# A change to a kernel

A Trainium2 kernel in raw Bass. Each change is traced through the code before it is run; then its result is given, and at the end why.

## The inputs

The reference program's inputs, by name, type and shape:

~~~text
x: float32 [8, 256, 512]
ctx_2048: float32 [8, 256, 512]
mask_Bx1x2048_bf1: bool [8, 1, 512]
mask_1x1xSxS2_fc1: float32 [1, 1, 256, 256]
mask_Bx1xSxS2_ff1: float32 [8, 1, 256, 256]
L0_xattn_Wq: float32 [256, 256]
L0_xattn_bq: float32 [256]
L0_xattn_Wk: float32 [256, 256]
L0_xattn_bk: float32 [256]
L0_xattn_Wv: float32 [256, 256]
L0_xattn_bv: float32 [256]
L1_xattn_ln1_s: float32 [512]
L1_xattn_ln1_b: float32 [512]
L1_xattn_w_qkv: float32 [512, 1536]
L1_xattn_b_qkv: float32 [1536]
L1_xattn_w_ao: float32 [512, 512]
L1_xattn_b_ao: float32 [512]
L1_xattn_ln2_s: float32 [512]
L1_xattn_ln2_b: float32 [512]
L1_xattn_w_q: float32 [512, 512]
L1_xattn_b_q: float32 [512]
L1_xattn_w_kv: float32 [512, 1024]
L1_xattn_b_kv: float32 [1024]
L1_xattn_w_co: float32 [512, 512]
L1_xattn_b_co: float32 [512]
L1_xattn_ln3_s: float32 [512]
L1_xattn_ln3_b: float32 [512]
L1_xattn_w1: float32 [512, 2048]
L1_xattn_b1: float32 [2048]
L1_xattn_w2: float32 [2048, 512]
L1_xattn_b2: float32 [512]
~~~

## The kernel

This version passes the check below. Parts that the changes do not touch are left out, as marked.

~~~python
from contextlib import ExitStack
import numpy as np
import concourse.bass as bass
from concourse import mybir
F32 = mybir.dt.float32
F32R = mybir.dt.float32r
U8 = mybir.dt.uint8
I32 = mybir.dt.int32
ALU = mybir.AluOpType
ACT = mybir.ActivationFunctionType
AX = mybir.AxisListType.X
P = 128
NB = 8
S = 256
D = 512
NH = 16
SB = S // P
DC = D // P
HG = 4
NG = NH // HG
# ... lines 21 to 30 left out
DMA = 16
NEG_LO, IS_LOW, ONE_AT, FAR_AT, FAR_OFF = range(5)
class Count:
    def __init__(self, sem, per, before=0):
        self.sem, self.per, self.before = sem, per, before
# ... lines 36 to 44 left out
        self.sem, self.n, self.base = sem, 0, 0
# ... lines 46 to 69 left out
        linked(eng.scalar_tensor_tensor(out=u, in0=u, scalar=-0.5, in1=var, op0=ALU.mult, op1=ALU.mult))
        linked(eng.scalar_tensor_tensor(out=var if part == 3 else y, in0=u, scalar=1.5, in1=y, op0=ALU.add, op1=ALU.mult))
def layer0(nc, d, g):
# ... lines 73 to 95 left out
    with ExitStack() as ctx:
        def sb(name, shape, dt=F32):
            return ctx.enter_context(nc.sbuf_tensor(name, shape, dt))
        def sem(name):
            return g["whole"].enter_context(nc.semaphore("l0_" + name))
# ... lines 101 to 108 left out
        with nc.sbuf_tensor("w_lo0", [P, SB, 2 * D + S], F32R) as w_lo0:
# ... lines 110 to 127 left out
        nmax = sb("nmax", [P, 2, DC, HG])
        wide = sb("wide", [P, DC, P], F32R)
        v = sb("v", [P, DC, NH, 4 * HD0])
# ... lines 131 to 134 left out
        x_hi, x_lo, c_hi, c_lo, w_hi0 = (g[name + "0"] for name in ("x_hi", "x_lo", "c_hi", "c_lo", "w_hi"))
# ... lines 136 to 148 left out
        s_ch, s_cl = sem("c_hi"), sem("c_lo")
# ... lines 150 to 197 left out
        def made(eng, name, n):
            eng.wait_ge(s_item, number[(name, n)] + 1)
# ... lines 200 to 203 left out
        g["gates"] = {
            "loads": [(s_big, 5 * DMA)],
            "q weights": [(s_wself[0], DMA)],
            "k weights": [(s_wself[1], DMA)],
            "v weights": [(s_wself[2], DMA)],
# ... lines 209 to 218 left out
    def sync(eng, lead):
        def load(b):
            eng.dma_start(c_in[:, b % 2, :, :], d["ctx"][b].rearrange("(h p) t -> p h t", p=P)).then_inc(s_load[b % 2], DMA)
# ... lines 222 to 237 left out
        eng.dma_start(c_in[:, 0, :, :], d["ctx"][0].rearrange("(h p) t -> p h t", p=P)).then_inc(s_first_c, DMA)
# ... lines 239 to 249 left out
        for dst, src in ((g["gb"][:], d["gb"]), (g["b_feat"][:], d["b_feat"]), (g["b1"][:], d["b1"]),
                         (g["b_self"][:], d["b_row"][:, 0:2, :]),
# ... lines 252 to 266 left out
        for w in range(2, GROUPS + 3):
# ... lines 268 to 275 left out
            if w % NG == 3 and b + 3 < NB:
                made(eng, "k", w)
# ... lines 278 to 280 left out
            if w == GROUPS - 2:
                made(eng, "k", GROUPS - 1)
# ... lines 283 to 286 left out
    def tensor(eng, lead):
        def item(name, n, parts=(0, 1)):
# ... lines 289 to 299 left out
            if name in "qk":
# ... lines 301 to 308 left out
                else:
                    k = "qk".index(name)
                    rests, src = ((s_xl, (x_hi, x_lo)), (s_cl, (c_hi, c_lo)))[k]
# ... lines 312 to 319 left out
            elif name == "v":
# ... lines 321 to 324 left out
                for t in range(DC):
# ... lines 326 to 328 left out
            else:
                eng.wait_ge(s_wide, n + 1)
                eng.matmul(bank, ident_r[:], q2[:, n % 2, :], start=True, stop=False)
                for j in range(DC):
                    mm = eng.matmul(bank[:, P * j:P * (j + 1)], wide[:, j, :], ident_r[:], start=False,
                                    stop=(j == DC - 1))
            if 1 in parts:
                mm.then_inc(s_item, 1)
        def scores(N, half):
            n, j, p = N // 8, N % 4, N % 8 // 4
            for i in range(2):
                r = rows_of(2 * p + i)
                lhsT, rhs = (q1, k1) if half == 0 else (q2, k2)
                slot = n % RING if half == 0 else n % 2
                mm = eng.matmul(ps[:, SC + 2 * (N % 2) + i, :], lhsT[r, slot, P * j:P * (j + 1)], rhs[r, n % RING, :],
                                start=(half == 0), stop=(half == 1))
            if half:
                mm.then_inc(s_score, 1)
        def turned(M, half):
            n, c, p = M // 8, M % 4, M % 8 // 4
            for i in range(2):
                r = rows_of(2 * p + i)
                lhsT, rhs = (k1, q1) if half == 0 else (k2, q2m)
                slot = n % RING if half == 0 else n % 2
                mm = eng.matmul(ps[:, ST + i, :], lhsT[r, n % RING, P * c:P * (c + 1)], rhs[r, slot, :],
                                start=(half == 0), stop=(half == 1))
            if half:
                mm.then_inc(s_st, 1)
        def weighted(M):
# ... lines 358 to 364 left out
            for k in range(2):
                mm = eng.matmul(ps[2 * QD * k:2 * QD * (k + 1), VB, :], v[:, c, HG * G + 2 * p + k, :],
                                prob[:, M % PROBS, k, :], start=(c == 0), stop=(c == DC - 1))
# ... lines 368 to 407 left out
    def vector(eng, lead):
        links = Links(s_link)
        links.start(0)
        def low_weights(k, c):
            if c == 0:
                made(eng, "qk"[k], NG - 1)
# ... lines 414 to 419 left out
        def low_context(b, c):
            eng.wait_ge(s_ch, b)
            eng.tensor_tensor(c_lo[:, c, :], c_in[:, b % 2, c, :], c_hi[:, c, :].bitcast(F32), ALU.subtract)\
# ... lines 423 to 444 left out
        def spread_maxima(n):
            eng.wait_ge(s_max, 8 * n + 8)
            if n:
                made(eng, "turn", n - 1)
# ... lines 449 to 454 left out
        def values(n):
            b, hf = n // 2, n % 2
            made(eng, "v", n)
            if b:
                eng.wait_ge(s_pv, 8 * (NG * (b - 1) + 2 * hf + 2))
            half = slice(NH // 2 * hf, NH // 2 * (hf + 1))
            eng.tensor_tensor(v[:, :, half, 0:HD0],
                              ps[:, MB, :].rearrange("p (c h e) -> p c h e", c=DC, e=HD0),
                              bv0[:, P * hf:P * (hf + 1)].rearrange("p (h e) -> p h e", e=HD0)[:, None, :, :]
                              .broadcast_to([P, DC, NH // 2, HD0]), ALU.add).then_inc(s_free, 1)
        def masked_x(b, h):
            if h == 0:
                made(eng, "q", NG * b + NG - 1)
# ... lines 468 to 596 left out
    def scalar(eng, lead):
# ... lines 598 to 602 left out
        def masks(b):
# ... lines 604 to 606 left out
            eng.activation(mask[b % 3][:], m_in[:, b, :], ACT.Copy).then_inc(s_mask, 1)
# ... lines 608 to 612 left out
        def high_k(n):
            made(eng, "k", n)
# ... lines 615 to 618 left out
        def take_q(n):
            made(eng, "q", n)
# ... lines 621 to 624 left out
            G = n % NG
# ... lines 626 to 629 left out
        def second_q(n):
            taken(eng, "q", n)
            if n >= 2:
                made(eng, "turn", n - 2)
            eng.activation(q2[:, n % 2, :], raw_q[:], ACT.Identity, bias=row[:, ONE_AT:ONE_AT + 1],
                           scale=row[:, IS_LOW:IS_LOW + 1]).then_inc(s_q2, 1)
        def take_turn(n):
            made(eng, "turn", n)
            if n >= 2:
                eng.wait_ge(s_st, 8 * (n - 2) + 8)
            eng.activation(q2m[:, n % 2, :], ps[:, MB, :], ACT.Copy).then_inc(s_free, 1)
        def take_values(n):
# ... lines 642 to 644 left out
            eng.activation(v_out[:, n % OUTS, :], ps[:, VB, :], ACT.Copy).then_inc(s_vout, 1)
        def high_x(b):
            arrived(eng, b)
            made(eng, "q", NG * b - 1)
            eng.activation(x_hi[:], X[:, b, :, :], ACT.Copy).then_inc(s_xh, 1)
        def high_context(b):
            made(eng, "k", NG * b - 1)
            eng.activation(c_hi[:], c_in[:, b % 2, :, :], ACT.Copy).then_inc(s_ch, 1)
        def high_weights(k, c):
            eng.activation(w_terms[k][0][:, c, :], w0[:, c, D * k:D * (k + 1)], ACT.Copy).then_inc(s_wh, 1)
# ... lines 655 to 708 left out
    def gpsimd(eng):
        def squares(n):
            taken(eng, "v", n)
            half = slice(NH // 2 * (n % 2), NH // 2 * (n % 2 + 1))
            vv = v[:, :, half, 0:HD0]
            eng.tensor_tensor(v[:, :, half, HD0:2 * HD0], vv, vv, ALU.mult).then_inc(s_sq, 1)
# ... lines 715 to 757 left out
        finish_variance(LAST - 1)
        finish_x(LAST - 1, 0)
        finish_x(LAST - 1, 1)
    return {"sync": sync, "tensor": tensor, "vector": vector, "scalar": scalar, "gpsimd": gpsimd}
def attention(nc, d, g):
    STEPS, UNITS, RUNS = 16, 8, 2 * NB
    X, ident, moments, rstd, ps = g["X"], g["ident"], g["moments"], g["rstd"], g["ps"]
    SC, PT, OB, IB, TB = 0, 2, 4, 7, 6
    SCALE = float(HD1) ** -0.5
    AHEAD = [("q", 0), ("k", 0), ("q", 1), ("k", 1), ("v", 0), ("v", 1)]
    ROLES = ("q", "k", "v", "out")
    TERMS = ((0, 0), (0, 1), (1, 0))
    def item_at(run, m):
        if m == 1 and 0 < run < RUNS:
            return ("k", 1, run)
        if m in (3, 5) and run:
            return ("out", m // 5, run - 1)
        at = {7: ("q", 0), 9: ("k", 0), 11: ("v", 0), 13: ("v", 1), 15: ("q", 1)}
        if m in at and run + 1 < RUNS:
            return at[m] + (run + 1,)
        return None
    G0 = NB * NG
    LOTS = [(None, (0, 0, 5)), (3, (0, 5, 7)), (5, (0, 7, 8), (1, 0, 4)), (9, (1, 4, 8))]
    FIRST = {2: ((2, 0),), 3: ((2, 1),), 4: ((2, 2),), 5: ((2, 3),), 13: ((3, 0),), 14: ((3, 1),), 15: ((3, 2), (3, 3))}
    CROSS = {3: ((0, 0),), 4: ((0, 1), (0, 2)), 5: ((0, 3),), 6: ((1, 0), (1, 1)), 7: ((1, 2), (1, 3)), 8: ((2, 0), (2, 1)),
             9: ((2, 2), (2, 3))}
    LATER = {9: ((3, 0),), 10: ((3, 1),), 11: ((3, 2),), 12: ((3, 3),)}
    def pieces_at(run, m):
        of = {0: FIRST, NB - 1: CROSS, NB: LATER}.get(run, {})
        return [(1 if run else 0, role, c) for role, c in of.get(m, ())]
    items = [x + (0,) for x in AHEAD] + [item_at(run, m) for run in range(RUNS + 1) for m in range(STEPS)
                                         if (run < RUNS or m in (3, 5)) and item_at(run, m)]
    number = {x: n for n, x in enumerate(items)}
    with ExitStack() as ctx:
        def sb(name, shape, dt=F32):
            return ctx.enter_context(nc.sbuf_tensor("at_" + name, shape, dt))
        def sem(name):
            return g["whole"].enter_context(nc.semaphore("at_" + name))
        c_hi = sb("c_hi", [P, DC, S], F32R)
        with nc.sbuf_tensor("at_c_raw", [P, DC, S], F32) as c_raw:
            pass
        c_lo = sb("c_lo", [P, DC, S], F32R)
        wo_hi = sb("wo_hi", [P, DC, D], F32R)
        b_cross = sb("b_cross", [P, 2, D])
        mask_cross = sb("mask_cross", [P, SB, S])
        h_hi = sb("h_hi", [P, NG, S], F32R)
        h_lo = sb("h_lo", [P, NG, S], F32R)
        xn = sb("xn", [P, SB, D])
        low = sb("low", [P, 2, 2, S], F32R)
        high = sb("high", [P, 2, 2, S], F32R)
        v = sb("v", [P, 2, SB, D])
        off = sb("off", [P, SB, S])
        stacks = {(name, n): sb(f"{name}_stack{n}", [3 * QD, HG, 2, S], F32R) for n in range(2) for name in "qk"}
        w_hi = [sb(f"w{name}_hi", [P, DC, D], F32R) for name in ROLES[:3]]
        with nc.sbuf_tensor("at_wo_raw", [P, DC, D], F32) as wo_raw:
            pass
        wo_lo = sb("wo_lo", [P, DC, D], F32R)
        x_hi = sb("x_hi", [P, DC, S], F32R)
        x_lo = sb("x_lo", [P, DC, S], F32R)
        t = sb("t", [P, 2, 2, S])
        nmax = sb("nmax", [P, 4, 2])
        prob = sb("prob", [P, 2, 2, S])
        probT = sb("probT", [P, 2, HG, SB, P])
        z = sb("z", [P, 2, SB, HG])
        rz = sb("rz", [P, SB, HG])
        rz_cols = sb("rz_cols", [P, SB, HG, QD])
        rz_wide = sb("rz_wide", [P, S])
        h_raw = sb("h_raw", [P, 2, S])
        six, guess = g["six"], g["guess"]
        masks, b_rows = (g["mask_self"], mask_cross), (g["b_self"], b_cross)
        s_rows = sem("rows")
        s_wo = sem("wo")
        s_w = [sem(f"w_{name}") for name in ROLES]
# ... lines 831 to 837 stand in the diff
        s_xlo = sem("x_lo")
        s_chi = sem("c_hi")
        s_clo = sem("c_lo")
        s_hhi = sem("h_hi")
        s_hlo = sem("h_lo")
        s_item = sem("item")
        s_free = sem("free")
        s_hi = sem("hi")
        s_lo = sem("lo")
        s_stack = {(name, n): sem(f"stack_{name}{n}") for name in "qk" for n in range(2)}
        s_third = {(name, n): sem(f"third_{name}{n}") for name in "qk" for n in range(2)}
        s_off = sem("off")
        s_score = sem("score")
        s_t = sem("t")
        s_max = sem("max")
        s_exp = sem("exp")
        s_turn = sem("turn")
        s_cpv = sem("cpv")
        s_cpa = sem("cpa")
        s_pv = sem("pv")
        s_rz = sem("rz")
        s_cols = sem("cols")
        s_sums = sem("sums")
        s_taken = sem("taken")
        s_norm = sem("norm")
        s_part = sem("part")
        s_link = sem("link")
        def gate(eng, name):
            for last, value in g["gates"][name]:
                eng.wait_ge(last, value)
        def weights(k, role):
            if role == 3:
                return (wo_hi, wo_lo, wo_raw)[k][:]
# ... lines 871 to 876 stand in the diff
            return v[:, 1, c // 2, S * (c % 2):S * (c % 2 + 1)]
        def made(eng, *x):
            eng.wait_ge(s_item, number[x] + 1)
        def taken(eng, *x):
            eng.wait_ge(s_free, number[x] + 1)
        def copied(eng, run, m):
            eng.wait_ge(s_cpv, 4 * run + m // 4 + 1)
            eng.wait_ge(s_cpa, 12 * run + m - m // 4)
        def stack(eng, run, name, n, parts):
            k = 0 if name == "q" else 1
            eng.wait_ge(s_lo, 4 * run + 2 * n + k + 1)
            dst, done = stacks[name, n], (s_third if parts == (2,) else s_stack)[name, n]
            if run == 0:
                gate(eng, "turned scores" if n else "turned but one")
            for a in parts:
                src = ((high, low, high) if name == "q" else (high, high, low))[a]
                for h in range(HG):
                    eng.dma_start(dst[QD * a:QD * (a + 1), h, :, :].bitcast(F32),
                                  src[QD * h:QD * (h + 1), k, :, :].bitcast(F32)).then_inc(done, DMA)
        def stacked(eng, run, name, n):
            eng.wait_ge(s_stack[name, n], 2 * HG * DMA * (run + 1))
            eng.wait_ge(s_third[name, n], HG * DMA * (run + 1))
    def sync(eng):
        def load_mask(b):
# ... lines 901 to 907 stand in the diff
                stack(eng, 0, *at[w, after], (0, 1))
        def runs():
            eng.dma_start(wo_raw[:], d["wo_self"]).then_inc(s_wo, DMA)
            for run in range(1, RUNS):
                if run == 6:
                    gate(eng, "finished")
                    eng.wait_ge(s_max, 5 * STEPS + 4)
# ... lines 915 to 923 stand in the diff
                if NB <= run < RUNS - 1:
                    eng.wait_ge(s_max, STEPS * run)
                    load_mask(run - NB + 1)
        return lead, runs
    def tensor(eng):
        def scores(run, m):
            T, j, p = m // 4, m // 2 % 2, m % 2
            if m % 8 == 0:
                for name in "qk":
                    stacked(eng, run, name, m // 8)
            for i in range(2):
                q, k = (stacks[name, T // 2][:, 2 * p + i, T % 2, :] for name in "qk")
                mm = eng.matmul(ps[:, SC + p, S * i:S * (i + 1)], q[:, P * j:P * (j + 1)], k, start=True, stop=True)
            mm.then_inc(s_score, 1)
        def turn(run, m):
            if m >= 2:
                copied(eng, run, m - 2)
            elif run:
                copied(eng, run - 1, STEPS - 1)
            for i in range(2):
                for c in range(SB):
                    k = SB * i + c
                    mm = eng.transpose(ps[:, PT + m % 2, P * k:P * (k + 1)], prob[:, m % 2, i, P * c:P * (c + 1)],
                                       ident[:])
            mm.then_inc(s_turn, 1)
        def pv(run, u):
            T, j = u // 2, u % 2
            copied(eng, run, 2 * u + 1)
            if u == 0:
                taken(eng, "v", 1, run)
            if j == 0 and (run or T >= 2):
                eng.wait_ge(s_norm, NG * run + T - 1)
            for c in range(SB):
                for k in range(HG):
                    mm = eng.matmul(ps[QD * k:QD * (k + 1), OB + T % 2, P * j:P * (j + 1)],
                                    v[:, run % 2, c, QD * (HG * T + k):QD * (HG * T + k + 1)], probT[:, u % 2, k, c, :],
                                    start=(c == 0), stop=(c == SB - 1))
            mm.then_inc(s_pv, 1)
        def item(name, n, run, parts=(0, 1)):
            at = number[name, n, run]
            if 0 in parts and at:
                eng.wait_ge(s_free, at)
            bank = ps[:, IB, :]
            role, layer = ROLES.index(name), run // NB
            if n == 0 and 0 in parts:
                if run in ((0, NB) if name == "out" else (1, NB)):
                    eng.wait_ge(s_wlo, 4 * (4 * layer + role) + 4)
                if name == "out":
                    eng.wait_ge(s_hlo, NG * run + 2)
                if name == "q":
                    eng.wait_ge(s_x if run == 0 else s_xlo, 2 if run == 0 else 2 * run)
                if name == "k" and run >= NB:
                    eng.wait_ge(s_clo, 2 * (run - NB) + 2)
            if name == "out":
                if n == 0 and 1 in parts:
                    eng.wait_ge(s_hlo, NG * run + 4)
                src = (h_hi, h_lo)
            else:
                src = (x_hi, x_lo) if name == "q" or run < NB else (c_hi, c_lo)
            w = weights(0, role), weights(1, role), weights(2, role)
            whole = run == 0 and name != "out"
            if name in "qk":
                for T in parts:
                    out, col = bank[:, S * T:S * (T + 1)], slice(P * (2 * n + T), P * (2 * n + T + 1))
                    for c in range(DC):
                        if whole:
                            mm = eng.matmul(out, w[2][:, c, col], first_x(c),
                                            start=(c == 0), stop=(c == DC - 1))
                            continue
                        for k, (a, z_) in enumerate(TERMS):
                            mm = eng.matmul(out, w[a][:, c, col], src[z_][:, c, :],
                                            start=(c == 0 and k == 0), stop=(c == DC - 1 and k == 2))
            else:
                for c in range(DC // 2 * parts[0], DC // 2 * (parts[-1] + 1)):
                    rows = slice(P * n, P * (n + 1))
                    if whole:
                        mm = eng.matmul(bank, first_x(c)[:, rows], w[2][:, c, :],
                                        start=(c == 0), stop=(c == DC - 1))
                        continue
                    for k, (z_, a) in enumerate(TERMS):
                        mm = eng.matmul(bank, src[z_][:, c, rows], w[a][:, c, :],
                                        start=(c == 0 and k == 0), stop=(c == DC - 1 and k == 2))
# ... lines 1006 to 1020 left out
        def turn_sums(run, T):
            if T == 0 and run + 1 < RUNS:
# ... lines 1023 to 1030 left out
        def lead(w, s, after):
# ... lines 1032 to 1038 left out
            if step == 0:
                gate(eng, "q weights")
            if step == 3:
                gate(eng, "last turn")
                gate(eng, "k weights")
            if step == 9:
                gate(eng, "v weights")
# ... lines 1046 to 1049 left out
        def runs():
# ... lines 1051 to 1053 left out
            for run in range(RUNS):
                for m in range(STEPS):
# ... lines 1056 to 1058 left out
                    elif run + 1 < RUNS:
# ... lines 1060 to 1070 left out
                    if m in (1, 3) and run + 1 < RUNS:
                        if m == 1 and run:
                            eng.wait_ge(s_taken, NG * run)
                        turn_x(run + 1, m // 2)
                pv(run, UNITS - 1)
            turn_sums(RUNS - 1, NG - 1)
            item("out", 0, RUNS - 1)
            item("out", 1, RUNS - 1)
        return lead, runs
    def vector(eng):
        links = Links(s_link)
        links.start(0)
        def mask_off(n):
            eng.tensor_scalar(off[:], masks[n % 2][:], 1.0, -OFF, ALU.subtract, ALU.mult).then_inc(s_off, 1)
            eng.wait_ge(s_off, n + 1)
        def mask_of(run):
            return 0 if run < NB else (run - NB + 1) % 2
        def maxima(run, m):
            i, j, at = m % 2, m // 2 % 2, STEPS * run + m
            eng.wait_ge(s_score, at + 1)
            eng.scalar_tensor_tensor(out=t[:, i, :, :], in0=ps[:, SC + i, :].rearrange("p (h k) -> p h k", h=2), scalar=-SCALE,
                                     in1=masks[mask_of(run)][:, j, :][:, None, :].broadcast_to([P, 2, S]),
                                     op0=ALU.mult, op1=ALU.mult).then_inc(s_t, 1)
            eng.wait_ge(s_t, at + 1)
            for k in range(2):
                ins = eng.tensor_tensor_reduce(t[:, i, k, :], t[:, i, k, :], off[:, j, :], 1.0, NEVER,
                                               ALU.add, ALU.min, nmax[:, m % 4, k:k + 1])
            ins.then_inc(s_max, 1)
        def variances(n):
            for layer, first, last in LOTS[n][1:]:
                eng.tensor_scalar(rstd[:, layer, first:last, :], moments[:, first:last, :, 1], EPS, None, ALU.add)\
                   .then_inc(links.sem, 1)
                eng.wait_ge(links.sem, links.after())
            inverse_roots(n, 0)
        def inverse_roots(n, part):
            lot = LOTS[n][1:]
            at = slice(SB * (NB * lot[0][0] + lot[0][1]), SB * (NB * lot[-1][0] + lot[-1][2]))
            size = at.stop - at.start
            inverse_root_step(eng, links, part, rstd[:].rearrange("p n b s -> p (n b s)")[:, at], guess[:, 0, 0:size],
                              guess[:, 1, 0:size])
        def layer_norm(run):
            b = run % NB
            for s in range(SB):
                eng.tensor_scalar(xn[:, s, :], X[:, b, s, :], moments[:, b, s, 0:1],
                                  rstd[:, run // NB, b, s:s + 1], ALU.subtract, ALU.mult).then_inc(s_xn, 1)
        def high_parts(run, name, n):
            k = 0 if name == "q" else 1
            taken(eng, name, n, run)
            eng.tensor_copy(high[:, k, :, :], low[:, k, :, :].bitcast(F32)).then_inc(s_hi, 1)
        def values(run, n):
            made(eng, "v", n, run)
            if run >= 2:
                eng.wait_ge(s_pv, UNITS * (run - 1))
            if (run, n) == (NB, 0):
                eng.wait_ge(s_rows, DMA)
            eng.tensor_tensor(v[:, run % 2, n, :], ps[:, IB, :], b_rows[run // NB][:, 0, :], ALU.add)\
               .then_inc(s_free, 1)
        def residual(run, s):
            made(eng, "out", s, run)
            rows = X[:, run % NB, s, :]
            eng.tensor_tensor(rows, ps[:, IB, :], rows, ALU.add).then_inc(s_free, 1)
            taken(eng, "out", s, run)
            eng.tensor_tensor(rows, rows, b_rows[run // NB][:, 1, :], ALU.add).then_inc(s_part, 1)
        def statistics(run, s):
            eng.wait_ge(s_part, 2 * run + s + 1)
            eng.bn_stats(six[:], X[:, run % NB, s, :]).then_inc(links.sem, 1)
            eng.wait_ge(links.sem, links.after())
            eng.bn_aggr(moments[:, run % NB, s, :], six[:]).then_inc(links.sem, 1)
            eng.wait_ge(links.sem, links.after())
        def low_x(run, n):
            eng.wait_ge(s_x, 2 * run + n + 1)
            half = slice(2 * n, 2 * n + 2)
            eng.tensor_tensor(x_lo[:, half, :], xn[:, :, S * n:S * (n + 1)], x_hi[:, half, :].bitcast(F32),
                              ALU.subtract).then_inc(s_xlo, 1)
# ... lines 1145 to 1151 stand in the diff
            eng.wait_ge(s_pv, UNITS * run + 2 * G + 2)
            if NG * run + G >= 2:
                eng.wait_ge(s_hlo, NG * run + G - 1)
            eng.tensor_tensor(h_raw[:, G % 2, :], ps[:, OB + G % 2, 0:S], rz_wide[:], ALU.mult).then_inc(s_norm, 1)
        def low_heads(run, G):
            eng.wait_ge(s_hhi, NG * run + G + 1)
            eng.tensor_tensor(h_lo[:, G, :], h_raw[:, G % 2, :], h_hi[:, G, :].bitcast(F32),
                              ALU.subtract).then_inc(s_hlo, 1)
        def low_weights(layer, role, c):
            if layer == 0 and c == 0 and role < 3:
                made(eng, ROLES[role], 1, 0)
            eng.wait_ge(s_whi, 4 * (4 * layer + role) + c + 1)
            eng.tensor_tensor(weights(1, role)[:, c, :], weights(2, role)[:, c, :],
                              weights(0, role)[:, c, :].bitcast(F32), ALU.subtract).then_inc(s_wlo, 1)
        def lead(w, s):
            step = 8 * (w - G0) + s
            if step == -47:
                variances(0)
            if step in (-46, -41, -40):
                inverse_roots(0, (-46, -41, -40).index(step) + 1)
            if step == -6:
                layer_norm(0)
            if step == 2:
                high_parts(0, "q", 0)
            if step == 3:
                gate(eng, "loads")
                mask_off(0)
            if step == 5:
                high_parts(0, "k", 0)
            if step == 8:
                high_parts(0, "q", 1)
            if step == 9:
                eng.wait_ge(s_turned, 2)
                layer_norm(1)
            if step == 10:
                high_parts(0, "k", 1)
            if step in (11, 13):
                values(0, (step - 11) // 2)
            if step in (11, 12, 13, 14):
                for c in range(2):
                    low_weights(0, (step - 11) // 2, 2 * ((step - 11) % 2) + c)
        def runs(late):
            maxima(0, 0)
            maxima(0, 1)
# ... lines 1196 to 1201 stand in the diff
                        if m + 2 == STEPS and run + 1 >= NB:
                            eng.wait_ge(s_max, STEPS * (run + 1))
                            b = run + 1 - NB
# ... lines 1205 to 1214 stand in the diff
                            eng.wait_ge(s_pv, UNITS * run + u - 1)
                        eng.tensor_copy(probT[:, u % 2, 2 * (m % 2):2 * (m % 2) + 2, :, :]
                                        .rearrange("p h c q -> p (h c q)"), ps[:, PT + m % 2, :]).then_inc(s_cpv, 1)
                    if m % 4 == 3:
                        eng.wait_ge(s_exp, STEPS * run + m + 1)
                        if T or run:
                            eng.wait_ge(s_cols, NG * run + T)
                        eng.reciprocal(rz[:], z[:, T % 2, :, :]).then_inc(s_rz, 1)
                    if m == 0 and 0 < run < RUNS - 1:
                        eng.wait_ge(s_xlo, 2 * run)
                        layer_norm(run + 1)
                    if m == 3 and run + 1 < RUNS:
                        low_x(run + 1, 0)
                    if m == 7 and NB <= run + 1 < RUNS:
                        low_context(run + 1, 1)
                    if m in (6, 8) and run:
                        statistics(run - 1, m // 2 - 3)
                    if m in (3, 5) and run:
                        residual(run - 1, m // 2 - 1)
                    if m == 4 and run + 1 < RUNS:
                        low_x(run + 1, 1)
                    if m == 6 and NB <= run + 1 < RUNS:
                        low_context(run + 1, 0)
                    if m == 0 and run:
# ... lines 1239 to 1244 stand in the diff
                        if (run, m) == (of[0], 9):
                            variances(n)
                        if run == of[0] and m in (10, 11, 12):
                            inverse_roots(n, m - 9)
                    if m in (11, 13) and run + 1 < RUNS:
                        values(run + 1, m // 2 - 5)
                    if m % 4 == 2 and m > 2:
                        normal(run, T - 1)
                    x = item_at(run, m)
                    if x and x[0] in "qk":
                        high_parts(x[2], x[0], x[1])
                    late(run, m)
            low_heads(RUNS - 1, 2)
            normal(RUNS - 1, NG - 1)
            low_heads(RUNS - 1, 3)
            for s in range(SB):
                residual(RUNS - 1, s)
                statistics(RUNS - 1, s)
        return lead, runs
    def scalar(eng):
        def probabilities(run, m):
            T, j, p = m // 4, m // 2 % 2, m % 2
            eng.wait_ge(s_max, STEPS * run + m + 1)
            for i in range(2):
                ins = eng.activation(prob[:, m % 2, i, :], t[:, p, i, :], ACT.Exp, scale=-1.0,
                                     bias=nmax[:, m % 4, i:i + 1],
                                     accum_out=z[:, T % 2, j, 2 * p + i:2 * p + i + 1])
            ins.then_inc(s_exp, 1)
        def take(name, n, run):
            made(eng, name, n, run)
            k, layer = 0 if name == "q" else 1, run // NB
            if n:
                stacked(eng, run, name, 0)
            elif run:
                stacked(eng, run - 1, name, 1)
            for T in range(2):
                ins = eng.activation(low[:, k, T, :].bitcast(F32), ps[:, IB, S * T:S * (T + 1)], ACT.Identity,
                                     bias=g["b_feat"][:, 2 * layer + k, 2 * n + T:2 * n + T + 1])
            ins.then_inc(s_free, 1)
        def take_x(run, n):
            eng.wait_ge(s_turned, 2 * run + n + 1)
            gb = g["gb"][:, run // NB, :, :]
            for c in range(2 * n, 2 * n + 2):
                for dst in ((x_hi[:, c, :], raw_x(c)) if run else (first_x(c),)):
                    ins = eng.activation(dst, ps[:, TB if run else IB, S * (c % 2):S * (c % 2 + 1)], ACT.Identity,
                                         bias=gb[:, 1, c:c + 1], scale=gb[:, 0, c:c + 1])
# ... lines 1291 to 1301 stand in the diff
                made(eng, "out", 1, run - 1)
            if G == 0 and run == 0:
                gate(eng, "regroups")
# ... lines 1305 to 1316 stand in the diff
            eng.activation(weights(0, role)[:, c, :], weights(2, role)[:, c, :], ACT.Copy).then_inc(s_whi, 1)
        def widen(run, T):
            eng.wait_ge(s_rz, NG * run + T + 1)
            if T or run:
                eng.wait_ge(s_sums, NG * run + T)
            eng.activation(rz_cols[:], rz[:][:, :, :, None].broadcast_to([P, SB, HG, QD]), ACT.Copy).then_inc(s_cols, 1)
        def take_spread(run, T):
            eng.wait_ge(s_sums, NG * run + T + 1)
            if T or run:
                eng.wait_ge(s_norm, NG * run + T)
            eng.activation(rz_wide[:], ps[:, TB, 0:S], ACT.Copy).then_inc(s_taken, 1)
        def lead(w, s):
            step = 8 * (w - G0) + s
            if step == -3:
                gate(eng, "loads")
            if step in (-3, -1):
                take_x(0, (step + 3) // 2)
            if step in (1, 4, 7, 9):
                take(*AHEAD[(1, 4, 7, 9).index(step)], 0)
            if step in (8, 10, 11, 12):
                n = (8, 10, 11, 12).index(step)
                if n % 2 == 0:
                    gate(eng, ("q weights", "k weights")[n // 2])
                for c in range(2):
                    high_weights(0, n // 2, 2 * (n % 2) + c)
        def runs(late):
            probabilities(0, 0)
            for run in range(RUNS):
                for m in range(STEPS):
                    u = m // 2
                    if run or m:
                        eng.wait_ge(s_turn, STEPS * run + m)
                    if m + 1 < STEPS:
                        probabilities(run, m + 1)
                    elif run + 1 < RUNS:
                        probabilities(run + 1, 0)
                    if m % 4:
                        eng.wait_ge(s_turn, STEPS * run + m + 1)
                        if run or u >= 2:
                            eng.wait_ge(s_pv, UNITS * run + u - 1)
                        eng.activation(probT[:, u % 2, 2 * (m % 2):2 * (m % 2) + 2, :, :]
                                       .rearrange("p h c q -> p (h c q)"), ps[:, PT + m % 2, :], ACT.Copy)\
                           .then_inc(s_cpa, 1)
                    if m % 4 == 1 and m > 1:
# ... lines 1361 to 1367 stand in the diff
                    x = item_at(run, m)
                    if x and x[0] in "qk":
                        take(*x)
                    if m % 4 == 0 and m or m == STEPS - 1:
                        widen(run, (m - 1) // 4)
                    if m in (5, 6) and NB <= run + 1 < RUNS:
                        high_context(run + 1, m - 5)
                    if m in (7, 11, 15):
                        high_heads(run, m // 4 - 1)
                    for x in pieces_at(run, m):
                        high_weights(*x)
                    if run == NB - 1 and m in (0, 2, 4):
                        load_weights(m // 2)
                    if (run, m) == (NB, 5):
                        load_weights(3)
                    late(run, m)
            take_spread(RUNS - 1, NG - 1)
            high_heads(RUNS - 1, 3)
        return lead, runs
    def gpsimd(eng):
        for run in range(RUNS):
            for n in range(2):
                for k in range(2):
                    if run:
                        eng.wait_ge(s_score, STEPS * (run - 1) + 8 * n + 8)
                    eng.wait_ge(s_hi, 4 * run + 2 * n + k + 1)
                    eng.tensor_tensor(low[:, k, :, :], low[:, k, :, :].bitcast(F32), high[:, k, :, :].bitcast(F32),
                                      ALU.subtract).then_inc(s_lo, 1)
                    stack(eng, run, "qk"[k], n, (2,))
    return {"sync": sync, "tensor": tensor, "vector": vector, "scalar": scalar, "gpsimd": gpsimd}
def roots_of_variances(eng, g, s_var, s_root, links):
    rstd = g["rstd"][:, 2, :, :]
    eng.tensor_scalar(rstd, g["moments"][:, :, :, 1], EPS, None, ALU.add).then_inc(s_var, 1)
    eng.wait_ge(s_root, 1)
    eng.reciprocal(rstd, rstd).then_inc(links.sem, 1)
    eng.wait_ge(links.sem, links.after())
def mlp(nc, d, g):
    X, ident, moments, rstd, ps = g["X"], g["ident"], g["moments"], g["rstd"][:, 2, :, :], g["ps"]
    NI = FC // 2
    RING = 2
    TURN = 3
    XB, HB, YB = 0, 2, 4
    with ExitStack() as ctx:
        def sb(name, shape, dt=F32):
            return ctx.enter_context(nc.sbuf_tensor("mlp_" + name, shape, dt))
        def sem(name):
            return g["whole"].enter_context(nc.semaphore("mlp_" + name))
        b2 = sb("b2", [P, D])
        w_in = [sb(f"w_in{k}", [P, 2, D]) for k in range(2)]
        w1_hi, w1_lo = (sb(n, [P, DC, FF], F32R) for n in ("w1_hi", "w1_lo"))
        w2_hi, w2_lo = (sb(n, [P, FC, D], F32R) for n in ("w2_hi", "w2_lo"))
        xn = sb("xn", [P, SB, D])
        xT = sb("xT", [P, DC, S])
        x_hi = sb("x_hi", [P, DC, S], F32R)
        x_lo = sb("x_lo", [P, DC, S], F32R)
        h = sb("h", [P, RING, 2, S])
        h_lo = sb("h_lo", [P, RING, 2, S], F32R)
        h_hi = sb("h_hi", [P, RING, 2, S], F32R)
        res = sb("res", [P, SB, D])
        s_var, s_root, s_link = sem("var"), sem("root"), sem("link")
        s_b2 = sem("b2")
        s_w_in = [[sem(f"w_in{k}{odd}") for odd in range(2)] for k in range(2)]
        s_w_hi = sem("w_hi")
        s_w1_lo = sem("w1_lo")
        s_w2_lo = sem("w2_lo")
        s_xn = Count(sem("xn"), SB)
        s_xt = Count(sem("xt"), 2)
        s_x = Count(sem("x"), 2)
        s_x_hi = Count(sem("x_hi"), 1)
        s_x_lo = Count(sem("x_lo"), 1)
        s_h = Count(sem("h"), NI)
        s_gelu = Count(sem("gelu"), NI)
        s_h_hi = Count(sem("h_hi"), NI)
        s_h_lo = Count(sem("h_lo"), NI)
        s_y = Count(sem("y"), NI)
        s_part = Count(sem("part"), SB)
# ... lines 1444 to 1449 left out
        def share_in(k, n):
            w = w_in[k][:, n % 2, :]
            return w if k else w.rearrange("p (c m) -> p c m", c=DC)
        with nc.Block() as block:
            @block.tensor
            def _(eng):
# ... lines 1456 to 1464 left out
                def hidden(batch, n, first):
# ... lines 1466 to 1471 left out
                    for i in range(2):
                        col = slice(P * (2 * n + i), P * (2 * n + i + 1))
                        terms = [(w, x, c) for c in range(DC) for w, x in ((w1_hi, x_hi), (w1_hi, x_lo), (w1_lo, x_hi))]
# ... lines 1475 to 1478 left out
                def output(batch, n, first):
# ... lines 1480 to 1482 left out
                    if n == 0 and not first:
                        eng.wait_ge(s_part.sem, s_part.at(batch - 1, SB))
# ... lines 1485 to 1503 left out
            def _(eng):
# ... lines 1505 to 1514 left out
                def high_weights(n):
                    for k, hi in enumerate((share1(w1_hi, n), share2(w2_hi, n))):
                        eng.wait_ge(s_w_in[k][n % 2], (n // 2 + 1) * DMA)
                        eng.activation(hi, share_in(k, n), ACT.Copy).then_inc(s_w_hi, 1)
# ... lines 1519 to 1545 left out
            def _(eng):
# ... lines 1547 to 1577 left out
                def batch_items(batch, first, last):
# ... lines 1579 to 1591 left out
                    for s in range(SB):
                        eng.tensor_tensor(res[:, s, :], ps[:, YB + s, :], b2[:], ALU.add)\
                           .then_inc(s_part.sem, 1)
                    for s in range(SB):
                        eng.wait_ge(s_part.sem, s_part.at(batch, s + 1))
# ... lines 1597 to 1614 left out
def build(nc, d):
    with ExitStack() as ctx:
        g = {"whole": ctx}
        g["ps"] = ctx.enter_context(nc.psum_tensor("ps", [P, 8, 512], F32))
        def keep(until, name, shape, dt=F32):
            g[name] = until.enter_context(nc.sbuf_tensor(name, shape, dt))
        keep(ctx, "X", [P, NB, SB, D])
        keep(ctx, "moments", [P, NB, SB, 2])
        keep(ctx, "rstd", [P, 3, NB, SB])
        keep(ctx, "ident", [P, P])
        keep(ctx, "row", [P, 5])
        keep(ctx, "gb", [P, 3, 2, DC])
        keep(ctx, "b_feat", [P, 4, DC])
        keep(ctx, "b1", [P, FC])
        with ExitStack() as attentions:
            with ExitStack() as first_terms:
                for name in ("x_hi", "x_lo", "c_hi", "c_lo"):
                    keep(first_terms, name + "0", [P, SB, D], F32R)
                keep(first_terms, "w_hi0", [P, SB, 2 * D], F32R)
            with ExitStack() as same:
                keep(same, "w_raw", [P, DC, 3 * D])
            keep(attentions, "w_lo", [P, DC, 3 * D], F32R)
            keep(attentions, "b_self", [P, 2, D])
# ... lines 1638 to 1671 left out
def kernel(**inputs):
# ... lines 1673 to 1693 left out
    arrays = {
        "x": a["x"],
        "ctx": a["ctx_2048"],
        "ctxT": a["ctx_2048"].transpose(0, 2, 1),
# ... lines 1698 to 1705 left out
        "w_cross": rows_to_partitions(np.concatenate([L1["w_q"], L1["w_kv"], L1["w_co"]], 1)),
# ... lines 1707 to 1726 left out
~~~

## The check

Each version is built for the chip and then run in the instruction-level simulator with its race detector on. The run must end, and the outputs must be finite and agree with the reference within bounds. A version can fail by a data race, a semaphore race, a deadlock, NaN or inf, wrong values, a read of memory that it has not written, or a refusal by the build. The simulator fills memory that was never written with NaN and refuses most reads of bytes that still belong to an earlier tile.

## Change 1, to the kernel above

~~~diff
--- before.py
+++ after.py
@@ -831,7 +831,7 @@
         s_whi = sem("w_hi")
         s_wlo = sem("w_lo")
         s_in = [sem(f"in{k}") for k in range(2)]
-        s_ctx = sem("ctx")
+        s_ctx = [sem(f"ctx{k}") for k in range(2)]
         s_xn = sem("xn")
         s_turned = sem("turned")
         s_x = sem("x")
@@ -871,6 +871,8 @@
             if k == 0:
                 return w_hi[role][:]
             return (None, g["w_lo"], g["w_raw"])[k][:, :, D * role:D * (role + 1)]
+        def raw_context(b):
+            return c_raw[:] if b < 2 else g["b_self"][:].rearrange("p n (a s) -> p (n a) s", s=S)
         def raw_x(c):
             return xn[:, c % 2, S * (c // 2):S * (c // 2 + 1)]
         def first_x(c):
@@ -901,7 +903,7 @@
             eng.dma_start(masks[(b + 1) % 2][:], d["mask_cross"][b].rearrange("a (j p) k -> p (a j) k", p=P))\
                .then_inc(s_in[(b + 1) % 2], DMA)
         def load_context(b):
-            eng.dma_start(c_raw[:], d["ctxT"][b].rearrange("(c p) s -> p c s", p=P)).then_inc(s_ctx, DMA)
+            eng.dma_start(raw_context(b), d["ctxT"][b].rearrange("(c p) s -> p c s", p=P)).then_inc(s_ctx[b % 2], DMA)
         def lead(w, after):
             at = {(G0, False): ("q", 0), (G0, True): ("k", 0), (G0 + 1, True): ("q", 1), (G0 + 2, False): ("k", 1)}
             if (w, after) in at:
@@ -915,9 +917,14 @@
                     eng.dma_start(b_cross[:], d["b_row"][:, 2:4, :]).then_inc(s_rows, DMA)
                     load_mask(0)
                     load_context(0)
-                if run > NB:
-                    made(eng, "k", 1, run - 1)
-                    load_context(run - NB)
+                if run == NB + 1:
+                    made(eng, "k", 1, NB)
+                    load_context(1)
+                    eng.wait_ge(s_part, 2 * NB)
+                    load_context(2)
+                if NB + 1 < run < RUNS - 1:
+                    eng.wait_ge(s_clo, 2 * (run - NB + 1))
+                    load_context(run - NB + 1)
                 for n in range(2):
                     stack(eng, run, "q", n, (0, 1))
                     stack(eng, run, "k", n, (0, 1))
@@ -1145,7 +1152,7 @@
         def low_context(run, n):
             eng.wait_ge(s_chi, 2 * (run - NB) + n + 1)
             half = slice(2 * n, 2 * n + 2)
-            eng.tensor_tensor(c_lo[:, half, :], c_raw[:, half, :], c_hi[:, half, :].bitcast(F32),
+            eng.tensor_tensor(c_lo[:, half, :], raw_context(run - NB)[:, half, :], c_hi[:, half, :].bitcast(F32),
                               ALU.subtract).then_inc(s_clo, 1)
         def normal(run, G):
             eng.wait_ge(s_taken, NG * run + G + 1)
@@ -1196,6 +1203,8 @@
             for run in range(RUNS):
                 for m in range(STEPS):
                     u, T = m // 2, m // 4
+                    if m == 2 and run:
+                        low_heads(run - 1, 3)
                     if m + 2 < STEPS:
                         maxima(run, m + 2)
                     elif run + 1 < RUNS:
@@ -1205,10 +1214,6 @@
                             eng.wait_ge(s_in[(b + 1) % 2], (b // 2 + 1) * DMA)
                             mask_off(b + 1)
                         maxima(run + 1, m + 2 - STEPS)
-                    if m == 1 and run:
-                        normal(run - 1, NG - 1)
-                    if m == 2 and run:
-                        low_heads(run - 1, 3)
                     if m % 4 == 0:
                         eng.wait_ge(s_turn, STEPS * run + m + 1)
                         if run or u >= 2:
@@ -1239,6 +1244,8 @@
                         low_heads(run - 1, 2)
                     if m in (8, 12):
                         low_heads(run, m // 4 - 2)
+                    if m == 0 and run:
+                        normal(run - 1, NG - 1)
                     for x in pieces_at(run, m):
                         low_weights(*x)
                     for n, of in enumerate(LOTS):
@@ -1291,11 +1298,11 @@
             ins.then_inc(s_x, 1)
         def high_context(run, n):
             if n == 0:
-                eng.wait_ge(s_ctx, DMA * (run - NB + 1))
+                eng.wait_ge(s_ctx[run % 2], DMA * ((run - NB) // 2 + 1))
                 if run > NB:
                     made(eng, "k", 1, run - 1)
             half = slice(2 * n, 2 * n + 2)
-            eng.activation(c_hi[:, half, :], c_raw[:, half, :], ACT.Copy).then_inc(s_chi, 1)
+            eng.activation(c_hi[:, half, :], raw_context(run - NB)[:, half, :], ACT.Copy).then_inc(s_chi, 1)
         def high_heads(run, G):
             eng.wait_ge(s_norm, NG * run + G + 1)
             if G == 0 and run:
@@ -1305,12 +1312,10 @@
             eng.activation(h_hi[:, G, :], h_raw[:, G % 2, :], ACT.Copy).then_inc(s_hhi, 1)
         def load_weights(role):
             made(eng, ROLES[role], 1, NB - 1)
-            for c in range(DC):
-                eng.dma_start(weights(2, role)[:, c, :], d["w_cross"][:, c, D * role:D * (role + 1)])\
-                   .then_inc(s_w[role], DMA)
+            eng.dma_start(weights(2, role), d["w_cross"][:, :, D * role:D * (role + 1)]).then_inc(s_w[role], DMA)
         def high_weights(layer, role, c):
             if c == 0 and layer:
-                eng.wait_ge(s_w[role], DC * DMA)
+                eng.wait_ge(s_w[role], DMA)
             if c == 0 and layer == 0 and role == 3:
                 eng.wait_ge(s_wo, DMA)
                 gate(eng, "moments")
@@ -1361,7 +1366,7 @@
                         take_spread(run, m // 4 - 1)
                     if m == 0 and run:
                         take_spread(run - 1, NG - 1)
-                    if m == 2 and run:
+                    if m == 1 and run:
                         high_heads(run - 1, 3)
                     if m in (2, 4) and run + 1 < RUNS:
                         take_x(run + 1, m // 2 - 1)
~~~

### Trace

1. Hunks in order.
 a. `s_ctx` becomes two semaphores.
 b. New `raw_context(b)`: `c_raw` for b < 2, else `g["b_self"]` viewed as four rows of 256.
 c. `load_context` writes `raw_context(b)` and increments `s_ctx[b % 2]`.
 d. Sync `runs`: contexts 1 and 2 at run 9, contexts 3 to 7 at runs 10 to 14, with waits on `s_part` and `s_clo`.
 e. `low_context` reads `raw_context(run - NB)`.
 f. Vector: `low_heads(run - 1, 3)` moves ahead of the maxima at m=2; `normal(run - 1, 3)` moves from m=1 to late m=0.
 g. `high_context`: new semaphore, new count, new source.
 h. `load_weights`: one DMA for each role; `high_weights` waits for `DMA`.
 i. Scalar: `high_heads(run - 1, 3)` moves from m=2 to m=1.

2. Operand shapes. `b_self` is [128, 2, 512] F32; `"p n (a s) -> p (n a) s"` with s=256 gives [128, 4, 256]. The n step is 512 and the a step is 256, so the merge is regular. `d["ctxT"][b]` as `p c s` is [128, 4, 256], the same shape. Activation and `tensor_tensor` read it from SBUF on all partitions, as they read `c_raw`. Nothing grows in SBUF; one semaphore is added.

3. Does anything still read `b_self` when context 2 lands there? Readers: `values` takes `b_rows[0][:, 0, :]`, last for run 7, executed at run 6; `residual` takes row 1, last as `residual(7, 0)` and `residual(7, 1)`, executed at run 8, m=3 and m=5. Each second add carries `.then_inc(s_part, 1)`, two per run, so 2*8 = 16 is reached exactly by `residual(7, 1)`. Sync executes `eng.wait_ge(s_part, 2 * NB)` before `load_context(2)`. The earlier `values` reads are on the same Vector queue, which the Trainium skill's PSUM page calls strict FIFO, and `values(7)` frees the bank for an item that the later residual depends on, so completion is chained too. `b_rows[1]` is `b_cross`, so later runs never want the old bytes. Closed.

4. Reuse of `b_self` by contexts 3 to 7. At run 10 sync waits `s_clo` >= 2*(10-8+1) = 6, which means both halves of contexts 0, 1 and 2 are subtracted. `low_context(10, n)` waits for `s_chi` 2*2+n+1, so the Scalar reads of context 2 are finished as well. Middle trip, run 12: wait 10, load context 5, after context 4. Last trip, run 14: wait 14, load context 7, after context 6. Run 15 loads nothing, and 0 to 7 is all eight.

5. Does context 1 still fit `c_raw`, whose bytes are those of `c_lo`? `c_raw` is released before `c_lo` of equal size is taken, so context 1 overwrites context 0's low part. Its readers are the k and v items of run 8; the last is ("k", 1, 8) at run 8, m=1, after v at run 7, m=11 and 13. `made(eng, "k", 1, NB)` covers it, and TensorE finishes matmuls in program order. For contexts 2 and up the subtraction is no longer in place: `c_lo` is written while `b_self` is read. Is `c_lo` free by then? `high_context(run, 0)` waits for `made(eng, "k", 1, run - 1)`, and `low_context` waits for its `s_chi`. Closed by that pair.

6. Counts of `s_ctx`. Run 8 waits index 0 for 16, run 9 index 1 for 16, run 10 index 0 for 32, run 11 index 1 for 32, run 15 index 1 for 64. Loads: 0, 2, 4, 6 on index 0 and 1, 3, 5, 7 on index 1; NB is even, so the parities agree. Two loads can be in flight (1 and 2) but on different semaphores, which heeds the Trainium skill's DMA warning about one semaphore for each in-flight slot. Can load 2 raise index 0 before the wait for 16 is met? It follows the completion of ("k", 1, 8), which needs `s_clo`, hence `s_chi`, hence that wait. Load 3 follows `s_clo` 6, after the run 9 wait. No foreign increment can satisfy a wait.

7. Can the new sync waits lock the run? At iteration 9 sync has already issued the stacks of run 8. `s_part` 16 needs Vector run 8, m=5; the stacks of run 9 it delays wait for q 0 of run 9, an item of run 8, m=7. Context 1, needed at Scalar run 8, m=5, is issued before the `s_part` wait. At iteration 10 sync waits for `low_context(10, 1)` at Vector run 9, m=7. That needs context 2, already issued, and no stack of run 10; `take("q", 0, 10)` asks only for `stacked(9, "q", 1)`. Context 3 is needed at run 10, m=5, later. The last, context 7, waits for run 13, m=7 and is used at run 14, m=5. No cycle.

8. Weights. `weights(2, role)` is [128, 4, 512] and so is `d["w_cross"][:, :, D*role:D*(role+1)]`. The four pieces become one DMA worth 16, and `high_weights` waits for 16. The four per-piece increments of 16 and the wait for 64 are gone. The guard `made(eng, ROLES[role], 1, NB - 1)` is unchanged, and 2 KiB runs over 128 partitions stay far below the descriptor limit.

9. `normal(r, 3)` at late m=0 of run r+1. It waits for `s_taken` 4r+4, from `take_spread(r, 3)` at Scalar m=0; `s_pv` 8r+8, from `pv(r, 7)` issued after run r's loop; `s_hlo` 4r+2, from `low_heads(r, 1)` at m=12. All data waits travel with it, so bank 5 and `h_raw[:, 1]` are still guarded.
 Could it block its own producer? Scalar m=0 first needs `probabilities(run, 1)`, whose maxima were done at the previous m=15. `take_spread` needs the last `turn_sums`, whose call site is left out. The printed `eng.wait_ge(s_taken, NG * run)` before `turn_x` at m=1 puts it ahead of that point on TensorE. `turn(run, 0)` and `turn(run, 1)` need only `copied(run - 1, 15)` and earlier exponentials; the k item at m=1 needs the q bank taken at m=15. Maxima 2 and the m=0 copy are issued by Vector before `normal`. Layer norm for the next run also comes first. The printed waits show no dependence on `maxima(run, 3)`.

10. `high_heads(run - 1, 3)` at Scalar m=1 waits for `s_norm` 4*run, given by step 9 without any Scalar m=1 work. `low_heads(run - 1, 3)` at Vector m=2 waits for `s_hhi` 4*run and now precedes `maxima(run, 4)`. Before that increment Scalar does `probabilities(run, 2)` (maxima from Vector m=0) and the copy after `turn(run, 1)`, which needs exponential 1. Neither needs maxima 4. At its printed point, `take("k", 1, run)` follows `take_spread` and the moved call. The `s_hhi` and `s_hlo` orders stay 2 then 3, and `s_hlo` 4*run still arrives before the out item's second part. The first trip, run 0, skips all three; the tail after run 15 is unchanged.

11. Weighing. The riskiest access is the context 2 load into `b_self`; `eng.wait_ge(s_part, 2 * NB)` closes it, and `s_clo` closes later reuse. The remaining doubt is the unseen position of the last `turn_sums` in the TensorE loop, which the printed `s_taken` wait limits to before `turn_x` at m=1. No fault was found, so the forecast is that the version passes.

Verdict before the run: it passes the check (chance of passing: 88 in 100).

### Result

The version passed the check. It also gave the right result on a Trainium2 chip.

## Why change 1 passed

A near version failed with a semaphore race:

~~~text
SemaphoreRace: SP (I-964) increments semaphore 168:at_ctx from 32 to 48 and is not ordered after Activation (I-19603)'s wait for it >= 32, which can be met by SP (I-962) (incremented it to 32) and also by this update: on hardware the wait may pass after either.
~~~

From that version to this one:

~~~diff
--- before.py
+++ after.py
@@ -832,5 +832,5 @@
         s_wlo = sem("w_lo")
         s_in = [sem(f"in{k}") for k in range(2)]
-        s_ctx = sem("ctx")
+        s_ctx = [sem(f"ctx{k}") for k in range(2)]
         s_xn = sem("xn")
         s_turned = sem("turned")
@@ -904,5 +904,5 @@
                .then_inc(s_in[(b + 1) % 2], DMA)
         def load_context(b):
-            eng.dma_start(raw_context(b), d["ctxT"][b].rearrange("(c p) s -> p c s", p=P)).then_inc(s_ctx, DMA)
+            eng.dma_start(raw_context(b), d["ctxT"][b].rearrange("(c p) s -> p c s", p=P)).then_inc(s_ctx[b % 2], DMA)
         def lead(w, after):
             at = {(G0, False): ("q", 0), (G0, True): ("k", 0), (G0 + 1, True): ("q", 1), (G0 + 2, False): ("k", 1)}
@@ -1299,5 +1299,5 @@
         def high_context(run, n):
             if n == 0:
-                eng.wait_ge(s_ctx, DMA * (run - NB + 1))
+                eng.wait_ge(s_ctx[run % 2], DMA * ((run - NB) // 2 + 1))
                 if run > NB:
                     made(eng, "k", 1, run - 1)
~~~

The easiest place to break was the completion count of the context loads. At run 9 sync issues `load_context(1)`, waits `s_part` for 16, and issues `load_context(2)`, with no wait between them on context 1's arrival. Two loads are then in flight.

In the near version both increment one `s_ctx`, and Scalar waits `DMA * (run - NB + 1)`, which is 32 at run 9. The message shows that wait as `>= 32`: one SP DMA takes the semaphore to 32, another from 32 to 48, and the second is not ordered after the wait. At 16 for each load, in the order 0, 1, 2, these are contexts 1 and 2. The Trainium skill's DMA page states the rule: a DMA's sixteen increments come from engines that finish independently, so with two in-flight DMAs on one semaphore a count that takes in the first and not the second can be met before the first has landed; it asks for one semaphore per in-flight slot.

Here `.then_inc(s_ctx[b % 2], DMA)` puts contexts 1 and 2 on different semaphores. Loads on the same one are ordered: context 3 follows `s_clo` 6, which needs the run 9 wait; context 4 follows `s_clo` 8, which needs the run 10 wait. The count `DMA * ((run - NB) // 2 + 1)` gives 16, 16, 32, 32, up to 64 at run 15.

The bytes of `b_self` are guarded by `eng.wait_ge(s_part, 2 * NB)` and then `s_clo`.

The trace in hindsight. Step 6 decided it: it found contexts 1 and 2 in flight together, placed them on different semaphores, and tied loads 2 and 3 to earlier waits; the `s_clo` waits of step 4 do the same for loads 4 to 7. Its counts recount correctly.

Step 5's "context 1 overwrites context 0's low part" rests on the allocator reusing the released space, which the printed order supports.

Step 9 rested on the left-out call of the last `turn_sums`. The pass settles in the simulator that the moved `normal` and `high_heads` do not lock, and the chip run gave the right result as well. Step 3's count of 16 and step 4's `s_clo` values also recount.

To carry over. When a change lets a second DMA load start before the consumer has waited for the first, the consumer's wait counts the first without the second, and nothing orders the second after the first's increments, check that the two increment different semaphores, and that each later load on the same semaphore is ordered after the wait for the earlier one or after the increments that this wait counts.
